# A change to a kernel

A Trainium2 kernel in raw Bass. Each change is traced through the code before it is run; then its result is given, and at the end why.

## The inputs

The reference program's inputs, by name, type and shape:

~~~text
x: float32 [16, 128, 1024]
ctx_4096: float32 [16, 128, 1024]
g_xattn: float32 [1]
g_ffn: float32 [1]
L0_xattn_weight: float32 [128, 128, 3]
L0_ffn_gate_w: float32 [1024, 8]
L0_ffn_up_w: float32 [1024, 2048]
L0_ffn_down_w: float32 [2048, 1024]
L0_ffn_fc1_w: float32 [1024, 512]
L0_ffn_fc2_w: float32 [512, 1024]
L0_ffn_expert_w: float32 [512, 512]
L0_ffn_ln_gamma: float32 [1024]
L0_ffn_ln_beta: float32 [1024]
~~~

## The kernel

This version passes the check below. Parts that the changes do not touch are left out, as marked.

~~~python
from contextlib import ExitStack
import concourse.bass as bass
from concourse import mybir
ALU = mybir.AluOpType
ACT = mybir.ActivationFunctionType
AX = mybir.AxisListType
F32 = mybir.dt.float32
F16 = mybir.dt.float16
BF16 = mybir.dt.bfloat16
I32 = mybir.dt.int32
P = 128
LN_EPS = 1e-5
COS_EPS = 1e-8
LOG_ACT = 10
LOG_W = 14
LAT_SHIFT = -15
HID_SHIFT = -45
WX, WG, WF1, WUP, W2E, WDN = range(6)
LO, HI = 0, 1
GROUP = 42
ORDER = [*(c for i in range(42) for c in (i, 43 + i, 86 + i)), 42, 85]
def flamingo_block(nc, x, ctx, g_xattn, g_ffn, w_xattn, w_gate, w_up, w_down, w_fc1, w_fc2,
                   w_expert, ln_gamma, ln_beta, out):
    B, C, T = x.shape
    IT = w_up.shape[1]
    LT = w_fc1.shape[1]
    NE = w_gate.shape[2]
    KB = T // P
    LAT = LT * P
    BB = 4
    NB = B // BB
    TOK = BB * C
    UT = LT + IT
    HALF = T // 2
    PAIR = TOK // 2
    G = 3
    NR = 4
    NSLOT = NR + G
    NT = T // P
    CTX = (NT + 1) * P
    D = B * T + 16
    S_IN = 16 * 2 * G
    T_ORDER = (2, 0, 1)
    with ExitStack() as es:
        def sb(name, shape, dt):
            return es.enter_context(nc.sbuf_tensor(name, shape, dt))
        def ps(name, shape):
            return es.enter_context(nc.psum_tensor(name, shape, F32))
        def sem(name):
            return es.enter_context(nc.semaphore(name))
        pair_dram = nc.dram_tensor("pair_scratch", (UT, P, 2 * KB * P), F16, kind="Internal").ap()
        sim_dram = nc.dram_tensor("sim_scratch", (G, D), F32, kind="Internal").ap()
        big = sb("big", [P, IT * T], F32)
        def up_raw(it):
            return big[:, it * T:(it + 1) * T].rearrange("p (k i) -> p k i", k=KB)
        dn = big[:, :].bitcast(F16).rearrange("p (c s h) -> p c s h", c=IT, s=2)
# ... lines 57 to 67 left out
        hid = sb("hid", [P, IT * TOK], F32)
# ... lines 69 to 83 left out
        ET = work[:, :, :].rearrange("p a (b l) -> p (a b) l", b=2)
# ... lines 85 to 95 left out
        scr = [scr_a[:, 0:T], scr_hid]
        f_b = [f_buf[:, :], hid[:, 5 * T:6 * T + 2]]
        U = [u_buf[:, :, :].bitcast(F16).rearrange("p g (s t) -> p g s t", s=2),
             lgb[:, 0:G * T].bitcast(F16).rearrange("p (g s t) -> p g s t", g=G, s=2)]
        U_first = [u_buf[:, :, :], lgb[:, 0:G * T].rearrange("p (g t) -> p g t", g=G)]
        S_first = [[sides_a[:, :], y[:, :], side_a[:, :]], [hid[:, (2 + k) * T:(3 + k) * T] for k in range(G)],
                   [big[:, (5 + k) * T:(6 + k) * T] for k in range(G)]]
        S_block = ([sides_a[:, :], y[:, :], scr[0]], [side_a[:, :], ring_f[:, 3, :], ring_f[:, 2, :]])
# ... lines 104 to 116 left out
        nmx = sb("nmx", [P, IT], F32)
        fro = sb("fro", [P, LT + IT], F32)
        amr = sb("amr", [P, 8], F32)
        wexp = sb("wexp", [P, 8], I32)
# ... lines 121 to 138 left out
        psR = ps("psR", [P, T])
        psP = ps("psP", [P, G, HALF])
        psM = ps("psM", [P, 512])
        up_bank = [psS[:, 0:512], psS[:, 512:1024], psR[:, 0:512], psR[:, 512:1024]]
        turn_bank = [psP[:, 2, :], psM[:, :]]
        norm_at = {WX: psP[:, 2, 8:10], WF1: psM[:, 500:501], WUP: psM[:, 0:IT], W2E: psM[:, 501:502],
                   WDN: psP[:, 2, 1:2]}
        def slot(t):
            s = t % NSLOT
            return ring[:, s] if s < NR else slot_u[:, s - NR]
        const_rdy = sem("const_rdy")
        small_in, g_in, gb_in = sem("small_in"), sem("g_in"), sem("gb_in")
        e_in, f2_in, f1_in = sem("e_in"), sem("f2_in"), sem("f1_in")
        upraw_in = [sem(f"upraw_in{k}") for k in range(IT // 2)]
        dnraw_in = [sem(f"dnraw_in{k}") for k in range(IT)]
        x_in = [sem(f"x_in{k}") for k in range(BB - 1)]
        x_first_in = [sem(f"x_first_in{k}") for k in range(BB)]
        ctx_in = sem("ctx_in")
        ctx_first_in = [sem(f"ctx_first_in{k}") for k in range(BB)]
        sim_in = [sem(f"sim_in{k}") for k in range(2)]
        sim_first = [sem(f"sim_first{k}") for k in range(BB)]
        simrow_out, edge_out = sem("simrow_out"), sem("edge_out")
        ring_in = [sem(f"ring_in{k}") for k in range(NR)]
        slot_out = [sem(f"slot_out{k}") for k in range(NSLOT)]
        out_done = sem("out_done")
        tanh_rdy = sem("tanh_rdy")
        amax_rdy, amax_all, scale_rdy = sem("amax_rdy"), sem("amax_all"), sem("scale_rdy")
        wx_hi, wx_rdy, gate_hi, gate_w_rdy = sem("wx_hi"), sem("wx_rdy"), sem("gate_hi"), sem("gate_w_rdy")
        w2_done, w2_out, w2_rdy, w2_sq = sem("w2_done"), sem("w2_out"), sem("w2_rdy"), sem("w2_sq")
        w2_hi, w2_lo = sem("w2_hi"), sem("w2_lo")
        fc1_hi, fc1_rdy = sem("fc1_hi"), sem("fc1_rdy")
        stg_hi, stg_rdy = sem("stg_hi"), sem("stg_rdy")
        dn_sq, dn_hi = sem("dn_sq"), sem("dn_hi")
        dn_rdy = [sem(f"dn_rdy{k}") for k in range(2)]
        prod1, prod0, prod_used = sem("prod1"), sem("prod0"), sem("prod_used")
# ... lines 174 to 179 left out
        p_done, comb = sem("p_done"), sem("comb")
        xn_rdy, tr_done, xt_hi, xt_rdy = sem("xn_rdy"), sem("tr_done"), sem("xt_hi"), sem("xt_rdy")
        xp_hi, xp_rdy, turn_begun, turned = sem("xp_hi"), sem("xp_rdy"), sem("turn_begun"), sem("turned")
        home_rdy = sem("home_rdy")
        up_done, up_evac = sem("up_done"), sem("up_evac")
        relu_rdy, sq_hid, h_hi, h_rdy = sem("relu_rdy"), sem("sq_hid"), sem("h_hi"), sem("h_rdy")
        l_hi = sem("l_hi")
        gate_done, rw_rdy = sem("gate_done"), sem("rw_rdy")
        s_done, r_done, s_evac, r_evac = sem("s_done"), sem("r_done"), sem("s_evac"), sem("r_evac")
        y_nrm, y_fin = sem("y_nrm"), sem("y_fin")
        r_half, nrm_half, fin_half = sem("r_half"), sem("nrm_half"), sem("fin_half")
        EARLY = NSLOT - NR
        W2_SPLIT = {5: (0, 1), 6: (1, 2), 9: (2, 3), 11: (3, 4)}
        DN_SQUARE = {t: (t - 2,) for t in range(2, IT)}
        DN_SQUARE[5] += (IT - 2,)
        DN_SQUARE[7] += (IT - 1,)
        SCALE_T = 16
        DN_SPLIT = {17: (0, 3), 18: (3, 6), 19: (6, 9)}
        DN_LATE = range(9, IT)
        DN_POOL = [5, 8, 11, 14]
        DN_DVE = [c for c in range(IT) if c not in DN_POOL]
        SIM_T = (3, 6, 9, 12)
        COS_T = 13
        X_T = 8
        XATTN_AT, XATTN_FIRST = (5, 0, 0, 0), (8, 12, 10, 6)
        def dn_lo_done(c):
            return (dn_rdy[1], DN_POOL.index(c) + 1) if c in DN_POOL else (dn_rdy[0], DN_DVE.index(c) + 1)
        def out_of(t):
            return slot_out[t % NSLOT], 16 * (t // NSLOT + 1)
        def sims_loads(m, j):
            if isinstance(m, int) and m == 0:
                return S_IN
            return S_IN * m if j == 0 else S_IN * (G * m - G + j)
        def x_loads(m, j):
            return 16 * (2 * m - 1 + j // (BB - 1)) if j % (BB - 1) == 0 else 16 * m
        def s_of(m, j):
            return S_first[j % 3] if isinstance(m, int) and m == 0 else S_block[min(j, 1)]
        def s_sem(m, j):
            return sim_first[j] if isinstance(m, int) and m == 0 else sim_in[min(j, 1)]
        def b_of(m, j):
            return j % 2 if isinstance(m, int) and m == 0 else 0
        def dn_raw(c):
            if c < IT - 2:
                return big[:, (c + 2) * T:(c + 3) * T]
            return lgb[:, LT * TOK + (c - IT + 2) * T:LT * TOK + (c - IT + 3) * T]
        block = es.enter_context(nc.Block())
        @block.sync
        def _(sp):
            def ahead(value):
                return value if isinstance(value, int) else sp.snap(sp.to_reg(value))
            def load_x(m, j):
                sp.dma_start(x_buf[j], x[bass.ds(BB * m + j, 1)].rearrange("o p t -> p (o t)"))\
                    .then_inc(x_in[j % (BB - 1)], 16)
            def store_out(n, j):
                sp.wait_ge(y_fin, ahead(BB * n + j + 1))
                sp.dma_start(out[bass.ds(BB * n + j, 1)].rearrange("o p t -> p (o t)"), y[:, :])\
                    .then_inc(out_done, 16)
            def load_ctx(m, j):
                q = BB * m + j
                if j > 0:
                    sp.wait_ge(prod_used, ahead(2 * q))
                sp.dma_start(scr_a[:, :], ctx[bass.ds(q, 1)].rearrange("o p t -> p (o t)"))\
                    .then_inc(ctx_in, 16)
            def store_sims(m):
                sp.wait_ge(simo_rdy, ahead(m + 1))
                for g, k in ((0, 0), (1, 1), (2, 0)):
                    row = sim_dram[g][bass.ds(BB * T * m + (1 if g == 0 else 0), BB * T)]
                    sp.dma_start(row.rearrange("(j p i) -> p j i", j=BB, p=P), simo[:, k])\
                        .then_inc(simrow_out, 16)
            def load_sims(m, j):
                rows = sim_dram[:, bass.ds((BB * m + j) * T, T)]
                for k, ends in enumerate((slice(0, 2), slice(0, 3, 2), slice(1, 3))):
                    sp.dma_start(s_of(m, j)[k][0:G * GROUP, :],
                                 rows.rearrange("(a g) t -> a g t", a=1).broadcast_to([GROUP, G, T]))\
                        .then_inc(s_sem(m, j), 16)
                    sp.dma_start(s_of(m, j)[k][G * GROUP:, :], rows[ends, :]).then_inc(s_sem(m, j), 16)
            def sims_used(m, j):
                q = BB * m + j
                by_vector, by_pool = ahead(2 * (q - BB) + 2), ahead(q - BB + 1)
                sp.wait_ge(f_lo_v, by_vector)
                sp.wait_ge(f_lo_p, by_pool)
            def turn(m, j):
                sp.wait_ge(xp_rdy, ahead(BB * (m - 1) + j + 1))
                sp.sem_inc(turn_begun, 1)
                sp.dma_start_transpose(xT[:, :, :, P * j:P * j + P].rearrange("p k s t -> p (k s) t"),
                                       x_pair.rearrange("p k s i -> p (k s i)")).then_inc(turned, 16)
            def load_tile(t):
                sp.dma_start(ring_f[:, t % NR, :].bitcast(F16), pair_dram[t]).then_inc(ring_in[t % NR], 16)
            def store_tile(t):
                sp.dma_start(pair_dram[t], slot(t).rearrange("p s k i -> p (s k i)"))\
                    .then_inc(slot_out[t % NSLOT], 16)
            def load_dn(c):
                sp.dma_start(dn_raw(c), w_down[P * c:P * c + P, :]).then_inc(dnraw_in[c], 16)
            def first_up_half():
                sp.wait_ge(p_done, 2 * BB)
                for c in (IT - 2, IT - 1):
                    load_dn(c)
                for it in range(IT):
                    sp.wait_ge(stg_rdy, it + 1)
                    store_tile(LT + it)
                    if it >= 2:
                        load_dn(it - 2)
                    if it == 2:
                        sp.wait_ge(tr_done, 2 * BB)
                        load_ctx(1, 0)
                        sp.wait_ge(w2_done, LT)
                        load_x(1, 0)
                    for j in range(1, BB):
                        if it == SIM_T[j]:
                            load_ctx(1, j)
                store_sims(1)
                first_sims(1)
                sp.wait_ge(w2_rdy, LT)
                load_x(1, 1)
            def first_sims(m):
                summed, stored, left = ahead(2 * BB * (m + 1)), ahead(48 * (m + 1)), ahead(16 * BB * (m - 1))
                sp.wait_ge(prod_used, summed)
                sp.wait_ge(simrow_out, stored)
                if not (isinstance(m, int) and m == 1):
                    sp.wait_ge(out_done, left)
                load_sims(m, 0)
            def up_half(n, phase_a):
                m = n + 1
                for t in range(NR, UT):
                    sp.wait_ge(up_done, ahead(UT * n + t - NR + 1))
                    load_tile(t)
                    if t == NR:
                        store_out(n - 1, BB - 1)
                        if phase_a:
                            load_ctx(m, 0)
                            sp.wait_ge(home_rdy, ahead(BB * n))
                            for j in range(2):
                                load_x(m, j)
                    if phase_a:
                        for j in range(1, BB):
                            if t == SIM_T[j] + 1:
                                load_ctx(m, j)
                        if t == COS_T + 3:
                            store_sims(m)
                            first_sims(m)
            def down_half(n, phase_a, first=False):
                m = n + 1
                for j in range(BB):
                    if not phase_a:
                        if j > 0:
                            store_out(n, j - 1)
                        continue
                    q = BB * m + j
                    if j == 0:
                        tiles, rows = ahead(UT * m), ahead(IT * m)
                        sp.wait_ge(up_done, tiles)
                        sp.wait_ge(h_rdy, rows)
                        if first:
                            for s in range(NR):
                                sp.wait_ge(slot_out[s], 16 * ((UT - 1 - s) // NSLOT + 1))
                        load_x(m, 2)
                        load_sims(m, 1)
                    else:
                        if j < BB - 1:
                            sims_used(m, j)
                            load_sims(m, j + 1)
                        store_out(n, j - 1)
                    if first and j == 0:
                        for k, done in enumerate((DN_DVE, DN_POOL)):
                            sp.wait_ge(dn_rdy[k], len(done))
                        sp.dma_start(gam, ln_gamma.rearrange("(a h) -> a h", a=1).broadcast_to([P, T]))\
                            .then_inc(gb_in, 16)
                        sp.dma_start(bet, ln_beta.rearrange("(a h) -> a h", a=1).broadcast_to([P, T]))\
                            .then_inc(gb_in, 16)
                    if j == 1:
                        sp.wait_ge(home_rdy, ahead(q - BB))
                        load_x(m, BB - 1)
                    if j == BB - 1:
                        load_tile(1)
                        sims_used(m, j)
                        for t in range(2, NR):
                            load_tile(t)
                        sp.wait_ge(home_rdy, ahead(q - BB))
                        load_tile(0)
                    turn(m, j)
            def load_up(k):
                sp.dma_start(big[:, 2 * k * T:(2 * k + 2) * T], w_up[:, 2 * k:2 * k + 2].rearrange("p a t -> p (a t)"))\
                    .then_inc(upraw_in[k], 16)
# ... lines 363 to 403 left out
        def _(pool):
            def products(m, j):
                q = BB * m + j
                pool.wait_ge(ctx_in, 16 * (q - BB + 1))
                pool.wait_ge(prod_used, 2 * q - 1)
                pool.tensor_tensor(sides_a[:, :], scr_a[:, 0:T], scr_a[:, P:CTX], ALU.mult)
                pool.drain().then_inc(prod1, 1)
                pool.tensor_tensor(scr_a[:, :], scr_a[:, :], scr_a[:, :], ALU.mult).then_inc(prod0, 1)
            def weigh(m, j):
                first = isinstance(m, int) and m == 0
                q = BB * m + j
                pool.wait_ge(f_rdy, q + 1)
                pool.wait_ge(s_sem(m, j), sims_loads(m, j))
                if first and j >= 2:
                    pool.wait_ge(p_done, 2 * (j - 1))
                if first:
                    for n, k in enumerate(T_ORDER[0:2]):
                        pool.tensor_tensor(U_first[j % 2][:, k, :], f_b[j % 2][:, k:k + T], s_of(m, j)[k],
                                           ALU.mult).then_inc(t_rdy, n + 1)
                    return
                for k in T_ORDER:
                    rows = s_of(m, j)[k]
                    pool.tensor_tensor(rows, f_b[b_of(m, j)][:, k:k + T], rows, ALU.mult).then_inc(t_rdy, 1)
            def f_lo(m, j):
                q, b, k = BB * m + j, b_of(m, j), T_ORDER[0]
                pool.wait_ge(f_hi, G * (q - BB) + 1)
                pool.tensor_tensor(U[b][:, k, 1, :], s_of(m, j)[k], U[b][:, k, 0, :], ALU.subtract)\
                    .then_inc(f_lo_p, 1)
            def finish(n, j):
                pool.wait_ge(y_nrm, BB * n + j + 1)
                pool.tensor_tensor(y[:, :], y[:, :], gam, ALU.mult)
                pool.drain()
                pool.tensor_tensor(y[:, :], y[:, :], home[:, j, :], ALU.add)
                pool.drain().then_inc(y_fin, 1)
            def keep(m, j):
                pool.wait_ge(xn_rdy, BB * m + j + 1)
                pool.tensor_tensor(home[:, j, :], x_buf[j], bet, ALU.add).then_inc(home_rdy, 1)
            def dn_lo(c):
                pool.wait_ge(dn_hi, c + 1)
                pool.tensor_scalar(dn_raw(c), dn_raw(c), wsc[:, WDN:WDN + 1], 1.0, ALU.mult, ALU.mult)
                pool.drain()
                pool.tensor_tensor(dn[:, c, LO, :], dn_raw(c), dn[:, c, HI, :], ALU.subtract)\
                    .then_inc(dn_rdy[1], 1)
            def move_w2(l0, l1):
                for l in range(l0, l1):
                    pool.wait_ge(w2_lo, l + 1)
                    pool.tensor_scalar(w2[:, l, HI, :], hi_tmp[:, l % 2, :], 1.0, 1.0, ALU.mult,
                                       ALU.mult).then_inc(w2_rdy, 1)
# ... lines 452 to 468 left out
            for j in range(BB):
                weigh(0, j)
            def up_half(n, phase_a, first=False):
                m = n + 1
                if not first:
                    finish(n - 1, BB - 1)
                    keep(n, BB - 1)
                if not phase_a:
                    return
                for j in range(BB):
                    products(m, j)
                    if first:
                        move_w2(*((0, 2), (2, 3), (3, 4), (4, 4))[j])
                weigh(m, 0)
                if first:
                    for c in DN_POOL[0:2]:
                        dn_lo(c)
            def down_half(n, phase_a, first=False):
                m = n + 1
                if not phase_a:
                    for j in range(BB - 1):
                        finish(n, j)
                    return
                f_lo(m, 0)
                for j in range(BB):
                    if first and j == 0:
                        for c in DN_POOL[2:]:
                            dn_lo(c)
                    if j < BB - 1:
                        weigh(m, j + 1)
                    if first and j == 0:
                        f_lo(m, 1)
                        pool.wait_ge(gb_in, 32)
                        pool.tensor_scalar(gam, gam, th[:, 1:2], 1.0, ALU.mult, ALU.mult)
                        pool.tensor_scalar(bet, bet, th[:, 1:2], 1.0, ALU.mult, ALU.mult)
                        pool.drain()
                        for k in range(BB):
                            pool.tensor_tensor(home[:, k, :], home[:, k, :], bet, ALU.add)
                        pool.drain()
                    if j > 0:
                        finish(n, j - 1)
                        keep(m, j - 1)
                    if j < BB - 1 and not (first and j == 0):
                        f_lo(m, j + 1)
# ... lines 513 to 520 left out
        def _(act):
            def std(k, q):
                act.wait_ge(var_rdy[k], q + 1)
                act.activation(sd[:, k, 1:2], sd[:, k, 0:1], ACT.Sqrt).then_inc(std_rdy[k], 1)
            def norms(m):
                act.wait_ge(s0_rdy, m + 1)
                act.activation(nrm[:, :, :], s0[:, :, :], ACT.Sqrt).then_inc(nrm_rdy, 1)
            def f_rows(m, j):
# ... lines 529 to 531 left out
                if first:
# ... lines 533 to 536 left out
                    act.activation(f, home[:, j, :], ACT.Identity, bias=rs_x[:, 1, j:j + 1],
                                   scale=rs_x[:, 0, j:j + 1]).then_inc(f_rdy, 1)
                else:
                    act.wait_ge(t_rdy, G * q)
                    act.activation(f, x_buf[j], ACT.Identity, bias=rs[:, LX, 1:2],
                                   scale=rs[:, LX, 0:1]).then_inc(f_rdy, 1)
            def f_his(m, j):
                q, b = BB * m + j, b_of(m, j)
                act.wait_ge(p_done, 2 * q)
                for n, k in enumerate(T_ORDER):
                    act.wait_ge(t_rdy, G * q + n + 1)
                    act.activation(U[b][:, k, 0, :], s_of(m, j)[k], ACT.Copy).then_inc(f_hi, 1)
            def x1_normal(m, j):
                first = isinstance(m, int) and m == 0
                act.wait_ge(rs_rdy[L1], BB * m + j + 1)
                act.activation(scr[j % 2 if first else 0], home[:, j, :] if first else x_buf[j],
                               ACT.Identity, bias=rs[:, L1, 1:2], scale=rs[:, L1, 0:1]).then_inc(xn_rdy, 1)
            def x_hi(m, j):
                act.drain()
                if not (isinstance(m, int) and BB * m + j == BB):
                    act.wait_ge(turned, 16 * (BB * (m - 1) + j))
                act.activation(x_pair[:, :, 0, :], scr[0].rearrange("p (k i) -> p k i", k=KB), ACT.Copy)\
                    .then_inc(xp_hi, 1)
            def first_xt_hi(j, h):
                act.wait_ge(tr_done, 2 * j + h + 1)
                act.activation(xT[:, 4 * h:4 * h + 4, 0, P * j:P * j + P],
                               turn_bank[h].rearrange("p (k t) -> p k t", k=4), ACT.Copy).then_inc(xt_hi, 1)
            def finish(n, j):
                q = BB * n + j
                std(LY, q)
                act.wait_ge(rs_rdy[LY], q + 1)
                act.activation(y[:, :], y[:, :], ACT.Identity, bias=rs[:, LY, 1:2],
                               scale=rs[:, LY, 0:1]).then_inc(y_nrm, 1)
            def take_s(n, j, phase_a):
                act.wait_ge(s_done, BB * n + j + 1)
                if not (isinstance(n, int) and BB * n + j == 0):
                    act.wait_ge(out_done, 16 * (BB * n + j))
                act.activation(y[:, :], psS[:, :], ACT.Copy, scale=c_s).then_inc(s_evac, 1)
            def up_half(n, phase_a, first=False):
                m = n + 1
                for t in range(UT):
                    act.wait_ge(up_done, UT * n + t + 1)
                    bank = up_bank[t % NR]
                    if t < LT:
                        act.activation(lat[:, t, 0, :], bank, ACT.Copy, scale=2.0 ** LAT_SHIFT)\
                            .then_inc(l_hi, 1)
                    else:
                        i = IT * n + t - LT
                        buf = hbuf[:, t % 2, :]
# ... lines 586 to 591 left out
                    if t >= LT:
                        act.wait_ge(sq_hid, i + 1)
                        act.activation(hT[:, t - LT, 0, :], hbuf[:, t % 2, :], ACT.Copy).then_inc(h_hi, 1)
                    if phase_a and t == X_T:
                        std(LX, BB * m)
                        f_rows(m, 0)
                    if phase_a and t == COS_T + first:
                        norms(m)
                    if first:
                        for l in range(*W2_SPLIT.get(t, (0, 0))):
                            w2_split_hi(l)
                        for c in DN_SQUARE.get(t, ()):
                            act.wait_ge(dnraw_in[c], 16)
                            act.activation(psP[:, 0:2, :], dn_raw(c).rearrange("p (h t) -> p h t", h=2), ACT.Square,
                                           accum_out=fro[:, LT + c:LT + c + 1])
                            act.drain().then_inc(dn_sq, 1)
                        for c in range(*DN_SPLIT.get(t, (0, 0))):
                            dn_split_hi(c)
                if first:
                    for s in range(NR, NSLOT):
                        act.wait_ge(slot_out[s], 16 * ((UT - 1 - s) // NSLOT + 1))
                if phase_a:
                    f_his(m, 0)
            def w2_split_hi(l):
                act.wait_ge(scale_rdy, 4)
                if l >= 2:
                    act.wait_ge(w2_rdy, l - 1)
                act.activation(hi_tmp[:, l % 2, :], w2_raw[:, l, :], ACT.Copy, scale=wsc[:, W2E:W2E + 1])\
                    .then_inc(w2_hi, 1)
            def dn_split_hi(c):
                act.wait_ge(scale_rdy, 5)
                if c >= 2:
                    act.wait_ge(*dn_lo_done(c - 2))
                act.activation(dn[:, c, HI, :], dn_raw(c), ACT.Copy, scale=wsc[:, WDN:WDN + 1])\
                    .then_inc(dn_hi, 1)
            def tile_hi(it):
                act.activation(slot(LT + it)[:, 0], up_raw(it), ACT.Copy, scale=wsc[:, WUP:WUP + 1])\
                    .then_inc(stg_hi, 1)
            def down_half(n, phase_a, first=False):
                m = n + 1
                for j in range(BB):
                    if first and j == 0:
                        for c in DN_LATE:
                            dn_split_hi(c)
                    if phase_a:
                        if j < BB - 1:
                            std(LX, BB * m + j + 1)
                            f_rows(m, j + 1)
                        std(L1, BB * m + j)
                        x1_normal(m, j)
                        x_hi(m, j)
                        if j < BB - 1:
                            f_his(m, j + 1)
                    take_s(n, j, phase_a)
                    if phase_a or j < BB - 1:
                        finish(n, j)
                if not phase_a:
                    std(LY, B - 1)
                    act.wait_ge(rs_rdy[LY], B)
                    for h in range(2):
                        yh = y[:, HALF * h:HALF * h + HALF]
                        act.activation(yh, yh, ACT.Identity, bias=rs[:, LY, 1:2], scale=rs[:, LY, 0:1])\
                            .then_inc(nrm_half, 1)
                    for h in range(2):
                        act.wait_ge(fin_half, h + 1)
                        act.dma_start(out[B - 1][:, HALF * h:HALF * h + HALF], y[:, HALF * h:HALF * h + HALF])\
                            .then_inc(out_done, 16)
            def up_square(it):
                act.wait_ge(upraw_in[it // 2], 16)
                act.drain()
                act.activation(squares, up_raw(it), ACT.Square, accum_out=nmx[:, it:it + 1])
            def w2_evac(l):
                act.wait_ge(w2_done, l + 1)
                if l == 2:
                    act.wait_ge(prod_used, 2 * BB)
                act.activation(w2_raw[:, l, :], (psS if l % 2 == 0 else psR)[:, :], ACT.Copy)\
                    .then_inc(w2_out, 1)
            def w2_squares(l):
                act.drain()
                act.activation(squares.rearrange("p k i -> p (k i)"), w2_raw[:, l, :], ACT.Square,
                               accum_out=fro[:, l:l + 1])
                act.drain().then_inc(w2_sq, 1)
            def ctx_squares(j):
                act.wait_ge(prod1, j + 1)
                act.activation(ctx_first[j], ctx_first[j], ACT.Square).then_inc(prod0, 1)
            act.dma_start(g_col[:, 0:1], g_xattn.rearrange("(a b) -> a b", a=1).broadcast_to([P, 1]))\
                .then_inc(g_in, 16)
# ... lines 679 to 747 left out
        def _(dve):
            def half_stats(k, src, h):
                dve.bn_stats(st[:, k, h, :], src[:, HALF * h:HALF * h + HALF])
            def stats(k, src, mvk, sdk, halves=(0, 1)):
                for h in halves:
                    half_stats(k, src, h)
                dve.drain()
                dve.bn_aggr(mvk, st[:, k, :, :].rearrange("p h s -> p (h s)"))
                dve.drain()
                dve.tensor_scalar(sdk[:, 0:1], mvk[:, 1:2], LN_EPS, None, ALU.add).then_inc(var_rdy[k], 1)
# ... lines 758 to 769 left out
            def normalise(k, q, src, scale, halves=(0, 1)):
                stats(k, src, mv[:, k, :], sd[:, k, :], halves)
                scale_bias(k, q, scale, mv[:, k, :], sd[:, k, :], rs[:, k, :])
            def sums(m, j):
                first = isinstance(m, int) and m == 0
                q = BB * m + j
                dve.wait_ge(prod1, q + 1)
                prods = prod_first[j % 2] if first else sides_a[:, :]
                dve.tensor_reduce(s1[:, j, :], prods.rearrange("p (i c) -> p i c", c=P), AX.X, ALU.add)\
                    .then_inc(prod_used, 1)
                dve.wait_ge(prod0, q + 1)
                rows = ctx_first[j] if first else scr_a[:, :]
                dve.tensor_reduce(s0[:, j, :], rows.rearrange("p (i c) -> p i c", c=P), AX.X, ALU.add)\
                    .then_inc(prod_used, 1)
            def cosines(m):
                dve.drain().then_inc(s0_rdy, 1)
                dve.wait_ge(nrm_rdy, m + 1)
                a, b, c = nrm[:, :, :], nt[:, 0], nt[:, 1]
                dve.tensor_scalar(a, a, COS_EPS, None, ALU.max)
                dve.drain()
                dve.reciprocal(b, a)
                dve.drain()
                dve.tensor_tensor(c, s0[:, :, :], b, ALU.mult)
                dve.drain()
                dve.tensor_tensor(a, a, c, ALU.add)
                dve.drain()
                dve.tensor_scalar(a, a, 0.5, COS_EPS, ALU.mult, ALU.max)
                dve.drain()
                dve.tensor_tensor(nt[:, 0, :, 0:NT], nrm[:, :, 0:NT], nrm[:, :, 1:NT + 1], ALU.mult)
                dve.tensor_tensor(nt[:, 1, :, 0:NT], nrm[:, :, 0:NT], nrm[:, :, 0:NT], ALU.mult)
                dve.drain()
                for k in range(2):
                    dve.reciprocal(nt[:, k, :, 0:NT], nt[:, k, :, 0:NT])
                dve.drain()
                if not (isinstance(m, int) and m == 0):
                    dve.wait_ge(simrow_out, 48 * m)
                dve.tensor_tensor(simo[:, 0], s1[:, :, :], nt[:, 0, :, 0:NT], ALU.mult)
                dve.tensor_tensor(simo[:, 1], s0[:, :, 0:NT], nt[:, 1, :, 0:NT], ALU.mult)
                dve.drain().then_inc(simo_rdy, 1)
            def fc1_los(t0, t1):
                for t in range(t0, t1):
                    dve.wait_ge(fc1_hi, t + 1)
                    dve.scalar_tensor_tensor(out=slot(t)[:, 1], in0=fc1_raw[:, t], scalar=wsc[:, WF1:WF1 + 1],
                                             in1=slot(t)[:, 0], op0=ALU.mult, op1=ALU.subtract)\
                        .then_inc(fc1_rdy, 1)
            def f_los(m, j):
                q, b = BB * m + j, b_of(m, j)
                for n, k in enumerate(T_ORDER[1:]):
                    dve.wait_ge(f_hi, G * (q - BB) + n + 2)
                    dve.tensor_tensor(U[b][:, k, 1, :], s_of(m, j)[k], U[b][:, k, 0, :], ALU.subtract)\
                        .then_inc(f_lo_v, 1)
            def weigh_last(j):
                dve.wait_ge(f_rdy, j + 1)
                dve.wait_ge(s_sem(0, j), sims_loads(0, j))
                if j >= 2:
                    dve.wait_ge(p_done, 2 * (j - 1))
                k = T_ORDER[2]
                dve.tensor_tensor(U_first[j % 2][:, k, :], f_b[j % 2][:, k:k + T], s_of(0, j)[k],
                                  ALU.mult).then_inc(t_first, 1)
            def combine(m, j):
                first = isinstance(m, int) and m == 0
                q = BB * m + j
                xr = home[:, j, :] if first else x_buf[j]
                for h in range(2):
                    xh = xr[:, HALF * h:HALF * h + HALF]
                    dve.wait_ge(p_done, 2 * q + h + 1)
                    dve.scalar_tensor_tensor(out=xh, in0=psP[:, h, :], scalar=c_first if first else c_x, in1=xh,
                                             op0=ALU.mult, op1=ALU.add).then_inc(comb, 1)
                dve.drain()
                normalise(L1, q, xr, 2.0 ** LOG_ACT)
            def x_stats(m, j):
                dve.wait_ge(x_in[j % (BB - 1)], x_loads(m, j))
                normalise(LX, BB * m + j, x_buf[j], 2.0 ** LOG_ACT)
# ... lines 843 to 869 left out
            def x_lo(m, j):
                dve.wait_ge(xp_hi, BB * (m - 1) + j + 1)
                dve.tensor_tensor(x_pair[:, :, 1, :], scr[0].rearrange("p (k i) -> p k i", k=KB),
                                  x_pair[:, :, 0, :], ALU.subtract).then_inc(xp_rdy, 1)
            def first_xt_lo(j, h):
                dve.wait_ge(xt_hi, 2 * j + h + 1)
                dst = xT[:, 4 * h:4 * h + 4, :, P * j:P * j + P]
                dve.tensor_tensor(dst[:, :, 1, :], turn_bank[h].rearrange("p (k t) -> p k t", k=4),
                                  dst[:, :, 0, :], ALU.subtract).then_inc(xt_rdy, 1)
            def pow2(lo, hi, src, mult, add):
                dve.tensor_scalar(src, src, 2.0 ** -80, None, ALU.max)
                dve.drain()
                dve.tensor_scalar(wexp[:, lo:hi], src.bitcast(I32), mult, add, ALU.mult, ALU.add)
                dve.drain()
                dve.tensor_scalar(wsc[:, lo:hi].bitcast(I32), wexp[:, lo:hi], -2.0 ** 23,
                                  (254 + LOG_W) * 2.0 ** 23, ALU.mult, ALU.add)
                dve.tensor_scalar(wp[:, lo:hi].bitcast(I32), wexp[:, lo:hi], 2.0 ** 23, None, ALU.mult)
                dve.drain()
            def take_r(n, j):
                q = BB * n + j
                dve.wait_ge(r_done, q + 1)
                dve.wait_ge(s_evac, q + 1)
                dve.scalar_tensor_tensor(out=y[:, :], in0=psR[:, :], scalar=rw[:, j:j + 1], in1=y[:, :],
                                         op0=ALU.mult, op1=ALU.add).then_inc(r_evac, 1)
            def y_stats(n, j):
                dve.drain()
                normalise(LY, BB * n + j, y, 1.0)
# ... lines 897 to 910 left out
            def w2_split_lo(l):
                dve.wait_ge(w2_hi, l + 1)
                dve.scalar_tensor_tensor(out=w2[:, l, LO, :], in0=w2_raw[:, l, :], scalar=wsc[:, W2E:W2E + 1],
                                         in1=hi_tmp[:, l % 2, :], op0=ALU.mult, op1=ALU.subtract)\
                    .then_inc(w2_lo, 1)
            def dn_lo(c):
                dve.wait_ge(dn_hi, c + 1)
                dve.scalar_tensor_tensor(out=dn[:, c, LO, :], in0=dn_raw(c), scalar=wsc[:, WDN:WDN + 1],
                                         in1=dn[:, c, HI, :], op0=ALU.mult, op1=ALU.subtract)\
                    .then_inc(dn_rdy[0], 1)
            def tile_lo(it):
                dve.wait_ge(stg_hi, it + 1)
                dve.scalar_tensor_tensor(out=slot(LT + it)[:, 1], in0=up_raw(it), scalar=wsc[:, WUP:WUP + 1],
                                         in1=slot(LT + it)[:, 0], op0=ALU.mult, op1=ALU.subtract)\
                    .then_inc(stg_rdy, 1)
            def norm_sum(k, c0, c1):
                dve.tensor_reduce(amx[:, k:k + 1], fro[:, c0:c1], AX.X, ALU.add)
                dve.drain().then_inc(amax_rdy, 1)
            def norm_scale(k, turn):
                dve.wait_ge(amax_all, turn)
                dve.tensor_copy(amr[:, k:k + 1], norm_at[k])
                dve.drain()
                pow2(k, k + 1, amr[:, k:k + 1], 2.0 ** -24, 63.5)
            def up_half(n, phase_a, first=False):
                m = n + 1
                for t in range(UT):
                    bank = up_bank[t % NR]
                    if t < LT:
                        dve.wait_ge(l_hi, LT * n + t + 1)
                        dve.scalar_tensor_tensor(out=lat[:, t, 1, :], in0=bank, scalar=2.0 ** LAT_SHIFT,
                                                 in1=lat[:, t, 0, :], op0=ALU.mult, op1=ALU.subtract)\
                            .then_inc(up_evac, 1)
                    else:
                        i = IT * n + t - LT
                        dve.wait_ge(relu_rdy, i + 1)
# ... lines 946 to 948 left out
                        dve.drain().then_inc(sq_hid, 1)
                    for j in range(BB if phase_a else 0):
                        if t == SIM_T[j] + first:
                            sums(m, j)
                    if first and EARLY + t < IT:
                        tile_lo(EARLY + t)
                    if t >= LT:
                        dve.wait_ge(h_hi, i + 1)
                        dve.tensor_tensor(hT[:, t - LT, 1, :], hbuf[:, t % 2, :], hT[:, t - LT, 0, :],
                                          ALU.subtract).then_inc(h_rdy, 1)
                    if phase_a and t == X_T:
                        x_stats(m, 0)
                    if phase_a and t == COS_T + first:
                        cosines(m)
                    if first and t == SCALE_T - 1:
                        dve.wait_ge(dn_sq, IT)
                        norm_sum(WDN, LT, LT + IT)
                    if first and t == SCALE_T:
                        norm_scale(WDN, 5)
                        dve.tensor_scalar(coef[:, 4:5], wp[:, WUP:WUP + 1], wp[:, WUP:WUP + 1],
                                          wp[:, WDN:WDN + 1], ALU.mult, ALU.mult)
                        dve.drain()
                        dve.tensor_scalar(c_s, coef[:, 4:5], 2.0 ** -17, None, ALU.mult)
                        dve.drain().then_inc(scale_rdy, 1)
                    if first:
                        for l in range(*W2_SPLIT.get(t, (0, 0))):
                            w2_split_lo(l)
                        for c in range(*DN_SPLIT.get(t, (0, 0))):
                            if c in DN_DVE:
                                dn_lo(c)
                routing(n)
                if phase_a:
                    f_los(m, 0)
            def down_half(n, phase_a, first=False):
                m = n + 1
                for j in range(BB):
                    if first and j == 0:
                        for c in DN_LATE:
                            if c in DN_DVE:
                                dn_lo(c)
                    if phase_a:
                        if j < BB - 1:
                            x_stats(m, j + 1)
                        combine(m, j)
                        x_lo(m, j)
                        if j < BB - 1:
                            f_los(m, j + 1)
                    if not phase_a and j == BB - 1:
                        last_rows()
                        continue
                    take_r(n, j)
                    y_stats(n, j)
# ... lines 1001 to 1036 left out
            dve.scalar_tensor_tensor(out=wx[:, :, 1, :], in0=wx_raw.rearrange("p (g o) -> p g o", g=G),
                                     scalar=wsc[:, WX:WX + 1], in1=wx[:, :, 0, :], op0=ALU.mult,
                                     op1=ALU.subtract).then_inc(wx_rdy, 1)
            dve.wait_ge(gate_hi, 1)
            dve.scalar_tensor_tensor(out=gate[:, :, NE:2 * NE], in0=gate_raw, scalar=wsc[:, WG:WG + 1],
                                     in1=gate[:, :, 0:NE], op0=ALU.mult, op1=ALU.subtract)\
                .then_inc(gate_w_rdy, 1)
            weigh_last(0)
            weigh_last(1)
# ... lines 1046 to 1085 left out
        def _(pe):
            def norm_over_rows(k, n, turn):
                pe.wait_ge(amax_rdy, turn)
                sums = nmx[:, :] if k == WUP else amx[:, k:k + n]
                pe.matmul(norm_at[k], ones_f[:, :], sums, start=True, stop=True,
                          skip_group_check=True).then_inc(amax_all, 1)
            def xattn(m, j):
                q, b = BB * m + j, b_of(m, j)
                pe.wait_ge(f_lo_v, 2 * (q - BB) + 2)
                pe.wait_ge(f_lo_p, q - BB + 1)
                pe.wait_ge(comb, 2 * q)
                for h in range(2):
                    for k in range(G):
                        for n, (w, v) in enumerate(((0, 0), (0, 1), (1, 0))):
                            mm = pe.matmul(psP[:, h, :], wx[:, k, w, :], U[b][:, k, v, HALF * h:HALF * h + HALF],
                                           start=(k == 0 and n == 0), stop=(k == G - 1 and n == 2))
                    mm.then_inc(p_done, 1)
            def xattn_first(j):
                pe.wait_ge(t_rdy, G * (j + 1))
                pe.wait_ge(t_first, j + 1)
                if j == 0:
                    pe.wait_ge(small_in, 32)
                else:
                    pe.wait_ge(comb, 2 * j)
                for h in range(2):
                    for n, k in enumerate(T_ORDER):
                        mm = pe.matmul(psP[:, h, :], wx_raw[:, P * k:P * k + P],
                                       U_first[j % 2][:, k, HALF * h:HALF * h + HALF], start=(n == 0), stop=(n == G - 1))
                    mm.then_inc(p_done, 1)
            def turn_first(j, h):
                if h == 0:
                    pe.wait_ge(xn_rdy, j + 1)
                if j > 0:
                    pe.wait_ge(xt_rdy, 2 * (j - 1) + h + 1)
                else:
                    pe.wait_ge(scale_rdy, h + 1)
                for k in range(4):
                    mm = pe.transpose(turn_bank[h][:, P * k:P * k + P],
                                      scr[j % 2][:, P * (4 * h + k):P * (4 * h + k) + P], ident[:, :])
                mm.then_inc(tr_done, 1)
            def tile(rows, t, cols):
                for k in range(KB):
                    for a, b in ((0, 0), (0, 1), (1, 0)):
                        mm = pe.matmul(up_bank[t % NR][:, cols], rows[:, a, k, :], xT[:, k, b, cols],
                                       start=(k == 0 and a == 0 and b == 0), stop=(k == KB - 1 and a == 1),
                                       skip_group_check=True)
                return mm
            def first_up_half():
                pe.wait_ge(xt_rdy, 2 * BB)
                for t in range(LT):
                    tile(slot(t), t, slice(PAIR, TOK)).then_inc(up_done, 1)
                    if t == 0:
                        norm_over_rows(WUP, IT, 3)
                norm_over_rows(W2E, 1, 4)
                for t in range(LT, UT):
                    pe.wait_ge(stg_rdy, t - LT + 1)
                    pe.wait_ge(up_evac, t - NR + 1)
                    tile(slot(t), t, slice(0, TOK)).then_inc(up_done, 1)
                    if t == SCALE_T:
                        norm_over_rows(WDN, 1, 5)
                gates(0)
            def up_half(n):
                pe.wait_ge(turned, 16 * BB * n)
                for t in range(UT):
                    pe.wait_ge(ring_in[t % NR], 16 * ((n - 1) * (UT // NR) + t // NR + 1))
                    if t >= NR:
                        pe.wait_ge(up_evac, UT * n + t - NR + 1)
                    else:
                        pe.wait_ge(s_evac if t < 2 else r_evac, BB * n)
                    tile(ring[:, t % NR], t, slice(0, TOK)).then_inc(up_done, 1)
                gates(n)
            def gates(n):
                if not (isinstance(n, int) and n == 0):
                    pe.wait_ge(rw_rdy, n)
                for j in range(BB):
                    c0 = 128 + 2 * NE * j
                    for k in range(KB):
                        pe.matmul(psM[:, c0:c0 + 2 * NE], xT[:, k, 0, P * j:P * j + P], gate[:, k, :],
                                  start=(k == 0), stop=False, skip_group_check=True)
                        mm = pe.matmul(psM[:, c0:c0 + NE], xT[:, k, 1, P * j:P * j + P], gate[:, k, 0:NE],
                                       start=False, stop=(k == KB - 1), skip_group_check=True)
                mm.then_inc(gate_done, 1)
# ... lines 1168 to 1179 left out
            def routed(j, l0, l1, halves=(0, 1)):
                for l in range(l0, l1):
                    for a, b in ((0, HI), (0, LO), (1, HI)):
                        for h in halves:
                            mm = pe.matmul(psR[:, HALF * h:HALF * h + HALF], lat[:, l, a, P * j:P * j + P],
                                           w2[:, l, b, HALF * h:HALF * h + HALF],
                                           start=(l == 0 and a == 0 and b == HI),
                                           stop=(l == LT - 1 and a == 1))
                return mm
            def down_half(n, phase_a, first=False):
                m = n + 1
                for j in range(BB):
                    q = BB * n + j
                    if j == 0:
                        pe.wait_ge(up_evac, UT * (n + 1) - 2)
                        pe.wait_ge(h_rdy, IT * (n + 1) - 2)
                        if first:
                            pe.wait_ge(w2_rdy, LT)
                    else:
                        pe.wait_ge(s_evac, q)
                    done = 0
                    if phase_a:
                        done = (XATTN_FIRST if first else XATTN_AT)[j]
                        shared(j, 0, done, first and j == 0)
                        xattn(m, j)
                    if j == 0:
                        shared(j, done, IT - 2, first)
                        done = IT - 2
                        pe.wait_ge(h_rdy, IT * (n + 1))
                    shared(j, done, IT, first and j == 0).then_inc(s_done, 1)
                    if j > 0:
                        pe.wait_ge(r_evac, q)
                    else:
                        pe.wait_ge(up_evac, UT * (n + 1))
                    if not phase_a and j == BB - 1:
                        for h in range(2):
                            routed(j, 0, LT, (h,)).then_inc(r_half, 1)
                        continue
                    routed(j, 0, LT).then_inc(r_done, 1)
# ... lines 1219 to 1256 left out
            turn_first(3, 1)
            pe.wait_ge(wx_rdy, 1)
            pe.wait_ge(gate_w_rdy, 1)
            first_up_half()
            down_half(0, True, first=True)
# ... lines 1262 to 1266 left out
def by_tile(w):
    rows, cols = w.shape
    return w.reshape(rows // P, P, cols // P, P).transpose(1, 2, 0, 3).reshape(P, cols // P, rows)
def kernel(**inputs):
# ... lines 1271 to 1275 left out
    B, C, T = x.shape
# ... lines 1277 to 1295 left out
    for name in laid:
        a = np.ascontiguousarray(laid[name])
        arrays[f"in_{name}"] = a
        args.append(nc.dram_tensor(f"in_{name}", a.shape, mybir.dt.from_np(a.dtype), kind="ExternalInput").ap())
    out = nc.dram_tensor("out_rows", tuple(x.shape), F32, kind="ExternalOutput").ap()
# ... lines 1301 to 1304 left out
~~~

## The check

Each version is built for the chip and then run in the instruction-level simulator with its race detector on. The run must end, and the outputs must be finite and agree with the reference within bounds. A version can fail by a data race, a semaphore race, a deadlock, NaN or inf, wrong values, a read of memory that it has not written, or a refusal by the build. The simulator fills memory that was never written with NaN and refuses most reads of bytes that still belong to an earlier tile.

## Change 1, to the kernel above

~~~diff
--- before.py
+++ after.py
@@ -151,6 +151,7 @@
         e_in, f2_in, f1_in = sem("e_in"), sem("f2_in"), sem("f1_in")
         upraw_in = [sem(f"upraw_in{k}") for k in range(IT // 2)]
         dnraw_in = [sem(f"dnraw_in{k}") for k in range(IT)]
+        dnsq_in = [sem(f"dnsq_in{k}") for k in range(IT - 2)]
         x_in = [sem(f"x_in{k}") for k in range(BB - 1)]
         x_first_in = [sem(f"x_first_in{k}") for k in range(BB)]
         ctx_in = sem("ctx_in")
@@ -189,14 +190,15 @@
         y_nrm, y_fin = sem("y_nrm"), sem("y_fin")
         r_half, nrm_half, fin_half = sem("r_half"), sem("nrm_half"), sem("fin_half")
         EARLY = NSLOT - NR
-        W2_SPLIT = {5: (0, 1), 6: (1, 2), 9: (2, 3), 11: (3, 4)}
-        DN_SQUARE = {t: (t - 2,) for t in range(2, IT)}
-        DN_SQUARE[5] += (IT - 2,)
-        DN_SQUARE[7] += (IT - 1,)
-        SCALE_T = 16
-        DN_SPLIT = {17: (0, 3), 18: (3, 6), 19: (6, 9)}
-        DN_LATE = range(9, IT)
-        DN_POOL = [5, 8, 11, 14]
+        W2_SPLIT = {8: (0, 1), 9: (1, 2), 12: (2, 3), 13: (3, 4)}
+        DN_SQUARE = {1: (0,), 2: (1,), 3: (2,), 4: (3, 14), 5: (4, 15), 6: (5, 6), 7: (7, 8), 8: (9,), 9: (10,),
+                     10: (11,), 11: (12, 13)}
+        SQUARED = [c for t in sorted(DN_SQUARE) for c in DN_SQUARE[t]]
+        DN_ROW = [2, 3, 4, 5, 6, 7, 2, 3, 4, 5, 6, 7, 4, 5]
+        SUM_T, SCALE_T = 11, 14
+        DN_SPLIT = {15: (0, 3), 16: (3, 6), 17: (6, 9), 18: (9, 12), 19: (12, 15)}
+        DN_LATE = range(15, IT)
+        DN_POOL = [1, 4, 7, 10, 13]
         DN_DVE = [c for c in range(IT) if c not in DN_POOL]
         SIM_T = (3, 6, 9, 12)
         COS_T = 13
@@ -218,6 +220,8 @@
             return sim_first[j] if isinstance(m, int) and m == 0 else sim_in[min(j, 1)]
         def b_of(m, j):
             return j % 2 if isinstance(m, int) and m == 0 else 0
+        def dn_first(c):
+            return hid[:, DN_ROW[c] * T:(DN_ROW[c] + 1) * T] if c < IT - 2 else dn_raw(c)
         def dn_raw(c):
             if c < IT - 2:
                 return big[:, (c + 2) * T:(c + 3) * T]
@@ -270,17 +274,28 @@
                     .then_inc(slot_out[t % NSLOT], 16)
             def load_dn(c):
                 sp.dma_start(dn_raw(c), w_down[P * c:P * c + P, :]).then_inc(dnraw_in[c], 16)
+            def load_dn_first(c):
+                if c >= 6:
+                    used = DN_ROW.index(DN_ROW[c]) if c < 12 else c - 4
+                    sp.wait_ge(dn_sq, SQUARED.index(used) + 1)
+                sp.dma_start(dn_first(c), w_down[P * c:P * c + P, :]).then_inc(dnsq_in[c], 16)
             def first_up_half():
                 sp.wait_ge(p_done, 2 * BB)
                 for c in (IT - 2, IT - 1):
                     load_dn(c)
+                sp.wait_ge(tr_done, 2 * BB)
+                sp.wait_ge(wx_rdy, 1)
+                sp.wait_ge(gate_w_rdy, 1)
+                for c in range(6):
+                    load_dn_first(c)
                 for it in range(IT):
                     sp.wait_ge(stg_rdy, it + 1)
                     store_tile(LT + it)
+                    if 5 <= it < 13:
+                        load_dn_first(it + 1)
                     if it >= 2:
                         load_dn(it - 2)
                     if it == 2:
-                        sp.wait_ge(tr_done, 2 * BB)
                         load_ctx(1, 0)
                         sp.wait_ge(w2_done, LT)
                         load_x(1, 0)
@@ -314,9 +329,10 @@
                         for j in range(1, BB):
                             if t == SIM_T[j] + 1:
                                 load_ctx(m, j)
-                        if t == COS_T + 3:
+                        if t == COS_T + 5:
                             store_sims(m)
-                            first_sims(m)
+                if phase_a:
+                    first_sims(m)
             def down_half(n, phase_a, first=False):
                 m = n + 1
                 for j in range(BB):
@@ -478,11 +494,11 @@
                 for j in range(BB):
                     products(m, j)
                     if first:
-                        move_w2(*((0, 2), (2, 3), (3, 4), (4, 4))[j])
+                        move_w2(*((0, 0), (0, 0), (0, 2), (2, 4))[j])
+                if first:
+                    for c in DN_POOL[0:3]:
+                        dn_lo(c)
                 weigh(m, 0)
-                if first:
-                    for c in DN_POOL[0:2]:
-                        dn_lo(c)
             def down_half(n, phase_a, first=False):
                 m = n + 1
                 if not phase_a:
@@ -492,7 +508,7 @@
                 f_lo(m, 0)
                 for j in range(BB):
                     if first and j == 0:
-                        for c in DN_POOL[2:]:
+                        for c in DN_POOL[3:]:
                             dn_lo(c)
                     if j < BB - 1:
                         weigh(m, j + 1)
@@ -601,9 +617,9 @@
                         for l in range(*W2_SPLIT.get(t, (0, 0))):
                             w2_split_hi(l)
                         for c in DN_SQUARE.get(t, ()):
-                            act.wait_ge(dnraw_in[c], 16)
-                            act.activation(psP[:, 0:2, :], dn_raw(c).rearrange("p (h t) -> p h t", h=2), ACT.Square,
-                                           accum_out=fro[:, LT + c:LT + c + 1])
+                            act.wait_ge(dnsq_in[c] if c < IT - 2 else dnraw_in[c], 16)
+                            act.activation(psP[:, 0:2, :], dn_first(c).rearrange("p (h t) -> p h t", h=2),
+                                           ACT.Square, accum_out=fro[:, LT + c:LT + c + 1])
                             act.drain().then_inc(dn_sq, 1)
                         for c in range(*DN_SPLIT.get(t, (0, 0))):
                             dn_split_hi(c)
@@ -620,6 +636,7 @@
                     .then_inc(w2_hi, 1)
             def dn_split_hi(c):
                 act.wait_ge(scale_rdy, 5)
+                act.wait_ge(dnraw_in[c], 16)
                 if c >= 2:
                     act.wait_ge(*dn_lo_done(c - 2))
                 act.activation(dn[:, c, HI, :], dn_raw(c), ACT.Copy, scale=wsc[:, WDN:WDN + 1])\
@@ -960,7 +977,7 @@
                         x_stats(m, 0)
                     if phase_a and t == COS_T + first:
                         cosines(m)
-                    if first and t == SCALE_T - 1:
+                    if first and t == SUM_T:
                         dve.wait_ge(dn_sq, IT)
                         norm_sum(WDN, LT, LT + IT)
                     if first and t == SCALE_T:
~~~

### Trace

1. The hunks in order:
 - Semaphores: adds `dnsq_in`, `IT - 2` of them.
 - Tables: `W2_SPLIT` moves later, `DN_SQUARE` is repacked, and `SQUARED`, `DN_ROW` and `SUM_T` are new. `SCALE_T` goes 16 to 14, `DN_SPLIT` covers chunks 0 to 14, `DN_LATE` starts at 15, and `DN_POOL` becomes `[1, 4, 7, 10, 13]`.
 - `dn_first(c)`: a view of `hid` rows 2 to 7, or `dn_raw` for the last two chunks.
 - SP: `load_dn_first`, six early loads into `hid`, eight more in the loop, and the `tr_done` wait hoisted.
 - SP later halves: `store_sims` at `COS_T + 5`, `first_sims` after the loop.
 - Pool `up_half`: `move_w2` later, three `dn_lo` before `weigh(m, 0)`.
 - Pool `down_half`: `dn_lo` for `DN_POOL[3:]`.
 - ACT: squares read `dn_first` under `dnsq_in`; `dn_split_hi` gains a wait on `dnraw_in[c]`.
 - DVE: `norm_sum(WDN)` at `SUM_T`.

2. Sizes. `DN_ROW` has 14 entries for `c < IT - 2`, so IT = 16. `W2_SPLIT` ends at (3, 4), and the other tables fit LT = 4. UT = 20, NR = 4, NSLOT = 7, EARLY = 3, BB = 4. With TOK = 512 and T = 1024, `hid` has 8 rows of T fp32.

3. Does any reuse of a `hid` row overwrite an unread chunk? `SQUARED` is [0,1,2,3,14,4,15,5,6,7,8,9,10,11,12,13]. Chunk 6 takes row 2 after `dn_sq` >= 1 (chunk 0). Chunk 10 takes row 6 after >= 6 (chunk 4 is sixth). Chunk 12 takes row 4 after >= 11 (chunk 8), and chunk 13 row 5 after >= 12 (chunk 9). Each threshold counts the row's last reader, and `act.drain().then_inc(dn_sq, 1)` signals it.

4. Does `hT` reach these rows too early? `hT` for tile t covers half a row, so, if it lies over `hid` in order (its declaration is left out), row 2 is written at t = 8, row 3 at 10, row 4 at 12, row 5 at 14, rows 6 and 7 from 16. The last squares from those rows are chunk 6 at t = 6, 7 at t = 7, 12 at t = 11, 13 at t = 11, 10 at t = 9 and 11 at t = 10. All precede the write.

5. What lived in rows 2 to 7 before? `S_first[1]` (rows 2 to 4) and `f_b[1]` (row 5 and two elements more) are read by `weigh` and `weigh_last`. Those readers precede `p_done` = 8, which SP waits for. The hoisted `tr_done` wait and the new `wx_rdy` and `gate_w_rdy` waits cover other tenants. The placement of `scr_hid`, `w2_raw` and `squares` is left out, so nothing is concluded about them.

6. Can the squares starve? ACT at t = 7 needs chunk 8, issued at SP it = 7 after `stg_rdy` 8, which DVE gives at t = 4. SP it = 6 first passes `load_ctx(1, 1)`, which needs `prod_used` >= 10 from `sums(1, 0)` at DVE t = 4. ACT at t = 11 needs chunk 13 from SP it = 12, ahead of that trip's `load_ctx(1, 3)`. It needs `stg_rdy` 13, from DVE t = 9, and chunk 12 lies behind `load_ctx(1, 2)`, which needs DVE t = 7. DVE's `dve.wait_ge(dn_sq, IT)` at t = 11 comes after its `sq_hid` and `h_rdy` work of that trip, so ACT can finish the squares.

7. The w2 chain. ACT `w2_split_hi(2)` at t = 12 needs `w2_rdy` >= 1. Pool gives it in `move_w2(0, 2)` after `products(1, 2)`, whose ctx row follows DVE t = 7, and `w2_lo` 2 comes at DVE t = 9. `products(1, 3)` needs `sums(1, 2)` at DVE t = 10, and its result is wanted at DVE t = 13. `w2_split_hi(3)` at t = 13 needs `w2_rdy` >= 2, from the same `move_w2(0, 2)`. No loop here.

8. Scale. PE sends WDN's row norm after tile 14, with `amax_rdy` 5 from DVE t = 11; DVE takes it at t = 14 and raises `scale_rdy` to 5; ACT first needs that at t = 15. The sum lands in bank `psP[:, 2]`, while the squares write banks 0 and 1.

9. Now the split of w_down, trip by trip, with `dn_split_hi(c)` waiting on `dn_lo_done(c - 2)`.
 - t = 15: chunks 0, 1, 2. Chunk 2 waits for chunk 0 on DVE, done in DVE's own t = 15 trip.
 - t = 16: chunks 3, 4, 5. Chunk 3 waits for chunk 1, `dn_rdy[1]` >= 1, from Pool's up half.
 - t = 17: chunk 6 waits for chunk 4, `dn_rdy[1]` >= 2.
 - t = 18: chunk 9 waits for chunk 7, `dn_rdy[1]` >= 3. Chunks 1, 4, 7 are exactly `DN_POOL[0:3]`, run before `weigh(m, 0)`.
 - t = 19: `DN_SPLIT[19]` is (12, 15). Chunk 12 waits for chunk 10, and `DN_POOL.index(10) + 1` = 4, so ACT waits for `dn_rdy[1]` >= 4.

10. Who gives the fourth increment? Pool's `dn_lo(10)` is in `DN_POOL[3:]`, thus in `down_half` at j == 0. Ahead of it on Pool stands `f_lo(m, 0)`, which holds `pool.wait_ge(f_hi, G * (q - BB) + 1)`; with q = 4 that is `f_hi` >= 1. The printed increment of `f_hi` is in ACT's `f_his`. ACT calls `f_his(m, 0)` for m = 1 only after the whole t loop of `up_half`, t = 19 included.

11. Could `f_hi` already be 1? Its thresholds count from q = BB: DVE waits for `G * (q - BB) + n + 2` and Pool for 1, so the m = 0 rows add nothing, and `weigh(0, j)` feeds unsplit `U_first`. A prior increment would break those counts in the passing version. So ACT at t = 19 waits for Pool, and Pool waits for ACT's later instruction. The older tables kept this open: chunks up to 8 in the loop needed only `dn_lo(6)` or earlier, and Pool chunks 11 and 14 were wanted only by `DN_LATE`, after `f_his`.

12. The others pile up behind it. DVE at t = 19 waits for `dn_hi` 13 in `dn_lo(12)`, PE's down half waits for later signals, and SP waits too. Nothing breaks the circle.

13. Remaining hunks. Moving `first_sims` after the loop leaves its waits intact: `prod_used`, `simrow_out` and `out_done` are all raised by earlier work, and `weigh` simply gets its rows later. `dn_split_hi`'s new `dnraw_in[c]` wait replaces the ordering that the squares used to give, and Pool and DVE inherit it through `dn_hi`.

14. Weighing. The row reuse in `hid` closes on printed lines except for tenants that are left out, so a race there is only possible. The circle between `act.wait_ge(*dn_lo_done(c - 2))` for c = 12 and Pool's `f_hi` wait is present on every schedule. The forecast is a hang near the end of the first up half.

Verdict before the run: it deadlocks (chance of passing: 3 in 100).

### Result

The version deadlocked.

~~~text
DeadlockException: Deadlock detected!
simulate(): machine quiescent with 11 timeline(s) still parked — deadlock:
  Core 0: ACT waits for PL, PL waits for ACT.
  The program has branches, so an instruction said to be still to come may never run.
  Core 0: ACT is stuck at I-1428 (Activation, kernel.py:642): dn_rdy1 (Sem198) is 3 and must be >= 4. PL I-798 (TensorTensor, kernel.py:461) would add 1, but comes 3 instructions after I-794, where PL is stuck; 1 more instruction would add to it.
  Core 0: PL is stuck at I-794 (TensorTensor, kernel.py:446): f_hi (Sem216) is 0 and must be >= 1. ACT I-1442 (Activation, kernel.py:564) would add 1, but comes 7 instructions after I-1428, where ACT is stuck; 23 more instructions would add to it.
  Core 0: DVE is stuck at I-2501 (TensorScalarPtr, kernel.py:935): dn_hi (Sem196) is 12 and must be >= 13. ACT I-1428 (Activation, kernel.py:642) would add 1, but ACT is stuck at it; 3 more instructions would add to it.
  Core 0: SP is stuck at I-226 (EventSemaphore, just before kernel.py:361): dn_rdy0 (Sem197) is 8 an
~~~

## Trying a fix

Steps 9 to 11 found this: ACT I-1428 has `dn_rdy1` at 3 and needs 4; Pool I-794 has `f_hi` at 0 and needs 1. The fourth `dn_lo` must precede Pool's `f_lo(m, 0)`; extending the up-half slice keeps the new split tables.

~~~diff
--- before.py
+++ after.py
@@ -497,5 +497,5 @@
                         move_w2(*((0, 0), (0, 0), (0, 2), (2, 4))[j])
                 if first:
-                    for c in DN_POOL[0:3]:
+                    for c in DN_POOL[0:4]:
                         dn_lo(c)
                 weigh(m, 0)
@@ -509,5 +509,5 @@
                 for j in range(BB):
                     if first and j == 0:
-                        for c in DN_POOL[3:]:
+                        for c in DN_POOL[4:]:
                             dn_lo(c)
                     if j < BB - 1:
~~~

Pool's `dn_lo(10)` needs only `dn_hi` 11, raised by ACT at t = 18, so ACT's wait at t = 19 can end. Chunk 13 stays late safely: only `dn_split_hi(15)` waits for it, after `f_his(m, 0)`. `weigh(m, 0)` now follows chunk 10, whose inputs need nothing from it. A remaining risk is a race in the later halves or left-out aliases, which the hang kept from running; a pass is likelier. Chance of passing: 85 in 100.

The patched version passed the check.

The pass confirms that the circle is gone and that no second fault showed in the simulator; the patched version was not run on a chip. The patch cures the fault and keeps the whole split schedule, but `weigh(m, 0)` now also stands behind `dn_lo(10)`. "must precede" is too strict: on the printed lines, leaving chunks 12 to 14 to `DN_LATE` would break this circle too, though that was not run. "only `dn_split_hi(15)` waits for it" is false: SP's `sp.wait_ge(dn_rdy[k], len(done))` counts chunk 13 too.

## Why change 1 failed

The deciding rule is from the code: each engine's stream meets its waits in program order, so a count wanted inside ACT's loop cannot come from a Pool call that stands behind a wait on ACT's work after that loop. Before the change, the loop asked Pool for chunk 5 alone, which its up half supplied. A chip would hang too; the Trainium skill's page "Debugging Trainium Hangs" lists unsatisfiable semaphore waits as a cause.

The trace in hindsight. The trace's forecast was right, and steps 9 to 11 decided it. One detail of step 11 is false: with 16 chunks no `dn_split_hi` waits for chunk 14's `dn_lo`, so of the old Pool chunks 11 and 14 only 11 was awaited by `DN_LATE`, and SP's wait on `dn_rdy[1]` counted both; the conclusion about the older tables stands. The printed `f_hi` of 0 settles step 11's question about an earlier increment. Step 4 assumed that `hT` lies over `hid` in order, and step 5 left tenants open, both on left-out declarations. The message does not reach either point; the patched version keeps the same `hid` rows, so its pass shows no race there in the simulator, without proving the assumed layout.

To carry over. When a schedule table moves work of a cross-engine chain into an earlier loop, recount for every trip which producer call supplies each awaited count, and check that no wait ahead of that call depends, directly or through other engines, on something the waiting engine issues only after its own wait.
